# A change to a kernel

A Trainium2 kernel in Tile. Each change is traced through the code before it is run; then its result is given, and at the end why.

## The inputs

From the reference program:

~~~python
kernel_name = 'mk_conv_preact_d2_conv_nhwc64_970ad4'
~~~

The reference program's inputs, by name, type and shape:

~~~text
x: float32 [1, 512, 512, 64]
L0_conv_src_mask: int32 [1, 512]
L0_conv_norm_scale: float32 [64]
L0_conv_norm_bias: float32 [64]
L0_conv_Wl: float32 [64, 128]
L0_conv_bl: float32 [128]
L0_conv_Wr: float32 [64, 128]
L0_conv_br: float32 [128]
L0_conv_Wlg: float32 [64, 128]
L0_conv_blg: float32 [128]
L0_conv_Wrg: float32 [64, 128]
L0_conv_brg: float32 [128]
L0_conv_Wog: float32 [64, 128]
L0_conv_bog: float32 [128]
L0_conv_out_norm_scale: float32 [128]
L0_conv_out_norm_bias: float32 [128]
L0_conv_Wo: float32 [128, 64]
L0_conv_bo: float32 [64]
L1_conv_src_mask: int32 [1, 512]
L1_conv_norm_scale: float32 [64]
L1_conv_norm_bias: float32 [64]
L1_conv_Wl: float32 [64, 128]
L1_conv_bl: float32 [128]
L1_conv_Wr: float32 [64, 128]
L1_conv_br: float32 [128]
L1_conv_Wlg: float32 [64, 128]
L1_conv_blg: float32 [128]
L1_conv_Wrg: float32 [64, 128]
L1_conv_brg: float32 [128]
L1_conv_Wog: float32 [64, 128]
L1_conv_bog: float32 [128]
L1_conv_out_norm_scale: float32 [128]
L1_conv_out_norm_bias: float32 [128]
L1_conv_Wo: float32 [128, 64]
L1_conv_bo: float32 [64]
~~~

## The kernel

This version passes the check below. Parts that the changes do not touch are left out, as marked.

~~~python
from contextlib import ExitStack
import concourse.bass as bass
import concourse.tile as tile
from concourse import mybir
from concourse._compat import with_exitstack
from concourse.masks import make_identity
F32 = mybir.dt.float32
I32 = mybir.dt.int32
AF = mybir.ActivationFunctionType
ALU = mybir.AluOpType
AX = mybir.AxisListType
PSUM = bass.MemoryType.PSUM
DRAM = bass.MemoryType.DRAM
P = 128
WIN = 4
NEAR = 2 * WIN + 1
S = 64
R4 = 4
JC = 128
JW = 24
JU = 8
NU = JC // JU
SUB = 4
LATE = 4
STEP = P - 2 * WIN
AW = S + 3 * WIN
HB = 8
HA = 8
NA = 4
NB = 32
GN_EPS = 1e-5
LN_EPS = 1e-6
_NAMES = [
# ... lines 34 to 36 left out
def col(v: bass.AP) -> bass.AP:
    return v.rearrange("(p o) -> p o", o=1)
def row(v: bass.AP) -> bass.AP:
    return v.rearrange("(o n) -> o n", o=1)
def mid(v: bass.AP, n: int) -> bass.AP:
    p, c = v.shape
    return v.unsqueeze(1).broadcast_to([p, n, c])
def last(v: bass.AP, n: int) -> bass.AP:
    p, c = v.shape
    return v.unsqueeze(2).broadcast_to([p, c, n])
class Chunk:
    def __init__(self, c: int, n: int):
        per = n // JC
        whole = (n // STEP) * per
        self.c, self.odd = c, c % 2
        self.b, cc = divmod(c, per) if c < whole else (n // STEP, 0)
        self.row = STEP * self.b
        self.tail = c == whole
        rows = n - self.row
        self.place = (JC - JW) * self.odd
        if self.tail:
            self.groups = [(self.row, JC * q) for q in range(P // rows)]
            spans = [(q * rows // R4, WIN // R4, rows // R4) for q in range(P // rows)]
        else:
            self.groups = [(self.row + 32 * r, JC * cc) for r in range(4)]
            spans = [(0, WIN // R4 if self.b else 0, (P - WIN) // R4)]
        self.rows = rows if self.tail else P
        self.wide = R4 * sum(hi - lo for _, lo, hi in spans)
        self.at = self.place + (JC - self.wide) * self.odd
        subs = [(k + self.odd) % SUB for k in range(SUB)]
        self.subs = subs
        self.steps = [(s, g) for s in subs for g in range(4)]
        if self.odd:
            self.steps[-4:] = [(0, g) for g in (3, 2, 0, 1)]
        self.units, col = [], self.at
        for q, (base, lo, hi) in enumerate(spans):
            i = lo
            while i < hi:
                ni = 1 if col % JU or i + 1 == hi else 2
                self.units.append((col, ni, base + i, R4 * i, q if self.tail else cc))
                col += ni * R4
                i += ni
        first = self.place + (JC - JW if not self.odd else 0)
        def turn(u):
            if self.tail:
                return 0
            if not self.odd:
                return 0 if u[1] == 1 else 1 if u[0] >= first else 2
            return 3 if JC <= u[0] < JC + JU else 0
        self.units.sort(key=lambda u: (turn(u), u[0]))
# ... lines 87 to 93 left out
):
    nc = tc.nc
    _, L, _, D = x.shape
    H = layers[0]["Wl"].shape[1]
    x, out = x[0], out[0]
    G = D // 2
    chunks = [Chunk(c, L) for c in range(L // STEP * (L // JC) + 1)]
    n_blocks = chunks[-1].b + 1
    const = ctx.enter_context(tc.tile_pool(name="const", bufs=1))
    sm = ctx.enter_context(tc.tile_pool(name="sm", bufs=2))
    dram = ctx.enter_context(tc.tile_pool(name="dram", bufs=1, space=DRAM))
    ps2 = ctx.enter_context(tc.tile_pool(name="ps2", bufs=2, space=PSUM))
    first = ctx.enter_context(ExitStack())
    ps = first.enter_context(tc.tile_pool(name="ps", bufs=3, space=PSUM))
    psa = first.enter_context(tc.tile_pool(name="psa", bufs=1, space=PSUM))
    mid_x = dram.tile([L, L, D], F32, name="mid_x")
    left_of = dram.tile([n_blocks, P, H * AW], F32, name="left_of")
    ident = const.tile([P, P], F32, name="ident")
    make_identity(nc, ident)
    same = const.tile([P, D], F32, name="same")
    nc.vector.tensor_tensor(same, ident[:, :D], ident[:, D:], ALU.add)
    pair = const.tile([P, G], F32, name="pair")
# ... lines 116 to 119 left out
    def one_bank():
        return ps.tile([P, 512], F32, tag="ps", name="bank")
    def two_banks():
        return ps2.tile([P, 1024], F32, tag="ps2", name="banks")
    def rsqrt(o: bass.AP, v: bass.AP, vec=nc.vector, e=nc.vector):
        p, n = v.shape
        t, u = (
            sm.tile([P, 3 * NB], F32, tag=f"rsqrt{i}", name="rsqrt", bufs=1)[:p, :n]
# ... lines 128 to 142 left out
    PARTS = (
# ... lines 144 to 147 left out
    def views(pack: bass.AP) -> dict:
        r, at = {}, 0
        for nm, n in PARTS:
            r[nm] = pack[:, at : at + n]
            at += n
        return r
    def runs(n0: int, n1: int):
        n = n0
        while n < n1:
            r, k = divmod(n, NEAR)
            m = min(NEAR - k, n1 - n)
            yield n - n0, r, k, m
            n += m
    def strided(v: bass.AP, at: int, *dims) -> bass.AP:
        return bass.AP(tensor=v.tensor, offset=v.offset + at, ap=[list(d) for d in dims])
    def fetch_layer(i: int, w: dict, tmp) -> dict:
        def new(nm: str, shape: list, dt=F32):
            f[nm] = tmp.tile(shape, dt, name=f"{nm}_{i}")
            return f[nm]
# ... lines 167 to 193 left out
    def solve_layer(i: int, f: dict, r: dict, tmp, half: bass.AP):
        raw, brow = f["raw"], f["brow"]
        nc.vector.tensor_scalar(brow, brow, 1.0 / D, None, ALU.mult)
        hb = tmp.tile([P, P], F32, tag="hb", name=f"hb{i}")
        nc.vector.tensor_scalar(hb, half, f["nb"], None, ALU.mult)
        aug = tmp.tile([P, 5 * H], F32, tag="aug", name=f"aug{i}")
# ... lines 200 to 210 left out
        tiny = tmp.tile([H, 1], F32, tag="tiny", name=f"tiny{i}")
        nc.vector.tensor_tensor(tiny, osc, osc, ALU.mult)
        nc.vector.tensor_scalar(tiny, tiny, 1e-37, None, ALU.is_lt)
        keep_os = tmp.tile([H, 1], F32, tag="keep_os", name=f"keep_os{i}")
# ... lines 215 to 218 left out
        inv = tmp.tile([H, 1], F32, tag="inv", name=f"inv{i}")
# ... lines 220 to 224 left out
        add = r["add"].rearrange("p (t c) -> p t c", c=D)
        nc.vector.tensor_copy(add[:, 0, :], pb[:, :D])
        mf = tmp.tile([1, L], F32, tag="mf", name=f"mf{i}")
        nc.vector.tensor_copy(mf, f["mi"])
        pm = one_bank()
        mt = tmp.tile([1, L], F32, tag="mt", name=f"mt{i}")
# ... lines 231 to 243 left out
        mq = tmp.tile([P, R4], F32, tag="mqf", name=f"mqf{i}")
# ... lines 245 to 248 left out
    def shifted(i: int, r: dict, tmp):
        add = r["add"].rearrange("p (t c) -> p t c", c=D)
        if i == 0:
            bias = tmp.tile([P, G], F32, name="bias")
            nc.vector.tensor_reduce(
                bias, add[:, 0, :].rearrange("p (g t) -> p g t", t=2), AX.X, ALU.add
            )
            nc.vector.scalar_tensor_tensor(bias, bias, 0.5, total, ALU.mult, ALU.add)
            spread(shift, bias)
        op = ALU.add if i else ALU.subtract
        nc.vector.tensor_tensor(add[:, 0, :], add[:, 0, :], shift, op)
        nc.vector.tensor_copy(add[:, 1, :], add[:, 0, :])
    def spread(o: bass.AP, v: bass.AP):
        nc.vector.tensor_copy(o.rearrange("p (g t) -> p g t", t=2), last(v, 2))
    ga = const.tile([P, D], F32, name="ga")
    gb = const.tile([P, D], F32, name="gb")
    def group_affine(mean: bass.AP, var: bass.AP, pool):
        ve = pool.tile([P, D], F32, name="g_ve")
        nc.vector.tensor_scalar(ve, var, GN_EPS, None, ALU.add)
        rsqrt(ga, ve)
        nc.vector.scalar_tensor_tensor(gb, mean, -1.0, ga, ALU.mult, ALU.mult)
    def input_stats(meanwhile):
        flat = x.rearrange("h w c -> (h w) c").rearrange("(p n) c -> p n c", p=P)
        per = L * L // P
        nt = min(128, per)
        n_t = per // nt
        with tc.tile_pool(name="gnx", bufs=3) as gx, tc.tile_pool(name="gns", bufs=1) as gs:
            st = gs.tile([P, G, n_t, 6], F32, name="gn_st")
            for t in range(n_t):
                xt = gx.tile([P, nt, D], F32, name="gn_x")
                en.sync.dma_start(xt, flat[:, t * nt : (t + 1) * nt, :])
                for g in range(G):
                    en.vector.bn_stats(st[:, g, t, :], xt[:, :, 2 * g : 2 * g + 2])
                meanwhile(t)
            parts = st.rearrange("p g t (s k) -> p g (t s) k", k=3)
            nm = 2 * n_t
            mean = gs.tile([P, G], F32, name="gn_mean")
            own = gs.tile([P, G], F32, name="gn_own")
            between = gs.tile([P, G], F32, name="gn_between")
            off = gs.tile([P, G, nm], F32, name="gn_off")
            nc.vector.tensor_reduce(mean, parts[:, :, :, 1], AX.X, ALU.add)
            nc.vector.tensor_scalar(mean, mean, 1.0 / nm, None, ALU.mult)
            nc.vector.tensor_tensor(off, parts[:, :, :, 1], last(mean, nm), ALU.subtract)
            nc.vector.tensor_reduce(own, parts[:, :, :, 2], AX.X, ALU.add)
            nc.vector.tensor_tensor(off, off, off, ALU.mult)
            nc.vector.tensor_reduce(between, off, AX.X, ALU.add)
            nc.vector.scalar_tensor_tensor(own, own, 1.0 / nt, between, ALU.mult, ALU.add)
            pm = one_bank()
            nc.tensor.matmul(pm[:, :G], lhsT=all_ones, rhs=mean, start=True, stop=True)
            tot = total
            nc.vector.tensor_scalar(tot, pm[:, :G], 1.0 / P, None, ALU.mult)
            dev = gs.tile([P, G], F32, name="gn_dev")
            nc.vector.tensor_tensor(dev, mean, tot, ALU.subtract)
            nc.vector.tensor_tensor(dev, dev, dev, ALU.mult)
            nc.vector.scalar_tensor_tensor(dev, own, 1.0 / nm, dev, ALU.mult, ALU.add)
            pv = one_bank()
            nc.tensor.matmul(pv[:, :G], lhsT=all_ones, rhs=dev, start=True, stop=True)
            var = gs.tile([P, G], F32, name="gn_var")
            nc.vector.tensor_scalar(var, pv[:, :G], 1.0 / P, None, ALU.mult)
            mc = gs.tile([P, D], F32, name="gn_mc")
            vc = gs.tile([P, D], F32, name="gn_vc")
            spread(mc, tot)
            spread(vc, var)
            group_affine(mc, vc, gs)
    pack = const.tile([P, n_pack], F32, name="pack")
    spare = dram.tile([P, n_pack], F32, name="spare")
    w = views(pack)
    class InOrder:
        def __init__(self, engine):
            self.engine = engine
        def __getattr__(self, name: str):
            f = getattr(self.engine, name)
            return lambda *a, **k: tc.keep_in_program_order(f(*a, **k))
    class en:
        tensor, vector, scalar, gpsimd, sync = map(
            InOrder, (nc.tensor, nc.vector, nc.scalar, nc.gpsimd, nc.sync)
        )
    zp = ctx.enter_context(tc.tile_pool(name="zp", bufs=12))
    class Unit:
        def __init__(self, at: int, group: tuple = None, s: int = 0, r: int = 0, near=None):
            self.at, self.group, self.s, self.r, self.near = at, group, s, r, near
    def load(src: bass.AP, u: Unit):
        u.z = zp.tile([P, JU, D], F32, tag="z", name="z")
        if u.near is None:
            i, j = u.group
            en.sync.dma_start(
                u.z.rearrange("p j c -> p (j c)"),
                strided(
                    src, (i * L + j + 32 * u.s) * D, (L * D, 32), (JU * D, 4), (1, JU * D)
                ),
            )
            return
        spans = [(0, u.near, u.near + JU)]
        if u.near + JU > NEAR * R4:
            spans = [(o, u.near, u.near + R4) for o in range(0, JU, R4)]
        for o0, n0, n1 in spans:
            for o, r, k, m in runs(n0, n1):
                z = u.z[:, o0 + o : o0 + o + m, :].rearrange("q m c -> q (m c)")
                at, q0, q1 = r * (L + 1) + k - WIN, 0, P
                pieces = []
                if r == 0 and k < WIN:
                    q0, g = 1, min(m, WIN - k)
                    pieces = [(0, 0, g, 0), (0, g, m, at + g)]
                if r == R4 - 1 and k + m > WIN + 1:
                    q1, g = P - 1, max(0, WIN + 1 - k)
                    end = (P - 1) * R4 * (L + 1) + at
                    pieces = [(P - 1, 0, g, end), (P - 1, g, m, L * L - m)]
                en.sync.dma_start(
                    z[q0:q1],
                    strided(
                        src, (q0 * R4 * (L + 1) + at) * D, (R4 * (L + 1) * D, q1 - q0), (1, m * D)
                    ),
                )
                for q, g0, g1, a in pieces:
                    if g0 < g1:
                        en.sync.dma_start(
                            z[q : q + 1, g0 * D : g1 * D],
                            strided(src, a * D, (D, 1), (1, (g1 - g0) * D)),
                        )
    def affine(u: Unit, engine):
        engine.tensor_tensor(u.z, u.z, mid(ga, JU), ALU.mult)
        engine.tensor_tensor(u.z, u.z, mid(gb, JU), ALU.add)
    def inner_stats(u: Unit, st: bass.AP, k: int):
        en.vector.bn_stats(st[:, k, :], u.z[:, 2 * k : 2 * k + 2, :].rearrange("p t c -> p c t"))
    def inner_norm(u: Unit):
        z = u.z.rearrange("p (k t) c -> p k t c", t=2)
        m = u.mean.unsqueeze(3).broadcast_to([P, JU // 2, 2, D])
        en.gpsimd.tensor_tensor(z, z, m, ALU.subtract)
        en.gpsimd.tensor_tensor(u.z, u.z, last(u.rs, D), ALU.mult)
    def transposed(u: Unit):
        if u.near is None and u.at > NU:
            u.pt = [two_banks().rearrange("c (n x) -> c n x", n=2)[:, :, : JU // 2 * S]]
            halves = [u.pt[0][:, n] for n in range(2)]
        else:
            halves = [one_bank()[:, : JU // 2 * S] for n in range(2)]
            u.pt = [h.unsqueeze(1) for h in halves]
        for k in range(JU // 2):
            for n in range(2):
                part = slice(n * S, (n + 1) * S)
                o = halves[n][:, k * S : (k + 1) * S]
                if u.near is None:
                    o = halves[n].rearrange("c (i k g) -> c k i g", i=16, k=4)[:, k]
                en.tensor.transpose(
                    o, u.z[part, 2 * k : 2 * k + 2, :].rearrange("p j c -> p (j c)"),
                    ident[part, part],
                )
    def kept(u: Unit):
        if u.near is None:
            if u.r == 0:
                zT[u.at // 4] = ztp.tile([P, 4, 512], F32, tag="zT", name="zT")
            u.t = zT[u.at // 4][:, u.r]
            to = u.t.rearrange("c (n x) -> c n x", n=2)
        else:
            u.t = ztg.tile([P, 512], F32, tag="zg", name="zn")
            to = u.t.rearrange("c (k n p) -> c n k p", n=2, p=S)
        for n, pt in enumerate(u.pt):
            v = pt if u.near is None else pt.rearrange("c n (k p) -> c n k p", p=S)
            en.scalar.activation(to[:, n : n + pt.shape[1]], v, AF.Identity, bias=1.0)
        if u.near is None:
            en.sync.dma_start(later[u.at // NU][:, u.s, u.r * 512 : (u.r + 1) * 512], u.t)
    def projected(of, q: int, w: bass.AP):
        pr = two_banks().rearrange("p (e k h) -> p e k h", e=2, k=2)
        for k in range(2):
            for e in range(2):
                part = slice(e * D, (e + 1) * D)
                en.tensor.matmul(
                    pr[:, e, k, :], lhsT=of(part, 2 * q + k), rhs=w[part], start=True, stop=True
                )
        return pr
    class Right:
        def __init__(self, n: int, g: int, at: int):
            self.n, self.g, self.at = n, g, at
    def right(u: Right, q: int, w: dict):
        t = zT[u.n].rearrange("c r (i k g) -> c k g (r i)", k=4, g=4)
        pr = projected(lambda part, k: t[part, k, u.g], q, w["right"])
        pr = pr.rearrange("p e k h -> p (e k) h")
        sg = wk.tile([P, 4, H], F32, tag="sg", name="sg", bufs=2)
        en.scalar.activation(sg, pr[:, :, H:], AF.Sigmoid)
        en.vector.tensor_tensor(
            RO[:, :, u.at + 4 * q : u.at + 4 * q + 4, :],
            pr[:, :, :H].rearrange("p j (h t) -> p h j t", t=2),
            sg.rearrange("p j (h t) -> p h j t", t=2), ALU.mult,
        )
    def left(u: Unit, q: int, w: dict):
        n0 = u.near + 4 * q
        pr = projected(
            lambda part, k: u.t[part].rearrange("c (k p) -> c k p", p=P)[:, k], q, w["left"]
        )
        sg = wk.tile([P, 4, H], F32, tag="sg", name="sg", bufs=2)
        en.scalar.activation(sg, pr.rearrange("p e k h -> p (e k) h")[:, :, H:], AF.Sigmoid)
        sg = sg.rearrange("p (e k) h -> p e k h", e=2)
        near = w["near"][:, n0 : n0 + 4].rearrange("p (k e) -> p e k", e=2).unsqueeze(3)
        en.gpsimd.tensor_tensor(sg, sg, near.broadcast_to([P, 2, 2, H]), ALU.mult)
        side = RO[:, :, JC + 32 : JC + 32 + NEAR * R4 // 2 * 2, :].rearrange("p h j t -> p h (j t)")
        side = side.rearrange("p h (t n) -> p h t n", t=2)
        for e in range(2):
            en.vector.tensor_tensor(
                side[:, :, :, n0 + e : n0 + 4 : 2].rearrange("p h t k -> p k h t"),
                pr[:, e, :, :H].rearrange("p k (h t) -> p k h t", t=2),
                sg[:, e].rearrange("p k (h t) -> p k h t", t=2), ALU.mult,
            )
        for r in range(R4):
            if not n0 < NEAR * (r + 1) <= n0 + 4:
                continue
            for q0, nq, row, a in spots:
                for t in range(2):
                    en.sync.dma_start(
                        strided(
                            left_of, ((row + r) * H + t) * AW + a + r,
                            (R4 * H * AW + R4, nq), (2 * AW, H // 2), (1, NEAR),
                        ),
                        side[q0 : q0 + nq, :, t, NEAR * r : NEAR * (r + 1)],
                    )
    spots = []
    for b in range(n_blocks - 1):
        for e in range(2):
            spots.append(((STEP * b + e * S) // R4, S // R4, b * P + e * S, WIN * e))
    tail = chunks[-1]
    for q in range(len(tail.groups)):
        spots.append((
            tail.row // R4, tail.rows // R4, tail.b * P + q * tail.rows,
            q * tail.rows % S // tail.rows * (tail.rows + WIN),
        ))
    def take_left(c: int, h: int) -> bass.AP:
        A = lp.tile([P, HA, AW], F32, tag="A", name="A")
        en.sync.dma_start(
            A.rearrange("p h a -> p (h a)"),
            left_of[chunks[c].b][:, h * HA * AW : (h + 1) * HA * AW],
        )
        return A
    def mix(c: Chunk, A: bass.AP, h0: int):
        W = c.wide
        m1 = W // 2 if c.tail else S
        m0 = W // 2 if c.tail else W - S + 2 * WIN
        v = m0 + m1 - W
        n = HB if HB * m0 <= 512 else HB // 2
        todo = []
        for h1 in range(h0, h0 + HB, n):
            pb = two_banks()
            ph = [
                pb[:, e * 512 : e * 512 + n * m].rearrange("j (h w) -> j h w", w=m)
                for e, m in enumerate((m0, m1))
            ]
            for h in range(n):
                for e in range(2):
                    part, o = slice(e * S, (e + 1) * S), ph[e][:, h]
                    a = A[part, h1 % HA + h]
                    if c.tail:
                        rhs = a[:, : 2 * (c.rows + WIN)].rearrange("p (q x) -> p q x", q=2)
                        rhs = rhs[:, :, 2 * WIN : c.rows + WIN]
                        o = o.rearrange("j (q x) -> j q x", q=2)
                    else:
                        rhs = a[:, WIN : WIN + m1] if e else a[:, S + 2 * WIN - m0 : S + 2 * WIN]
                    en.tensor.matmul(
                        o, lhsT=RO[part, (h1 + h) // 2, c.place : c.place + JC, h % 2], rhs=rhs,
                        start=True, stop=True,
                    )
            o = RO[:, h1 // 2 : (h1 + n) // 2, c.at : c.at + W, :]
            x, y = (p.rearrange("j (h t) w -> j h w t", t=2) for p in ph)
            en.scalar.copy(o[:, :, :m0], x)
            en.vector.tensor_copy(o[:, :, m0:], y[:, :, v:])
            if v:
                o = o[:, :, m0 - v : m0]
                todo.append((o, o, y[:, :, :v], ALU.add))
            if n < HB:
                en.vector.tensor_tensor(*todo.pop())
        return todo
    class Out:
        def __init__(self, c: Chunk, unit: tuple):
            self.chunk = c
            self.c, self.ni, self.i4, i, self.m = unit
            row, self.j = c.groups[self.m] if c.tail else c.groups[0]
            self.row, self.n_looks = row + i, 2 * self.ni
            self.k = c.units.index(unit)
            self.last = self.k == len(c.units) - 1
    def out_stats(o: Out, st: bass.AP, k: int):
        en.vector.bn_stats(
            st[:, k, :],
            RO[:, :, o.c + 2 * k : o.c + 2 * k + 2, :].rearrange("p h j t -> p h t j"),
        )
    def solve(w: dict, ins: list, outs: list, sti, sto):
        ni, no = len(ins) * JU, R4 * sum(o.ni for o in outs)
        spans = []
        for o in outs:
            n = R4 * o.ni
            if spans and spans[-1][0] == o.m:
                n += spans.pop()[1]
            spans.append((o.m, n))
        v = sm.tile([P, 3 * NB], F32, tag="var", name="var", bufs=1)[:, : ni + no]
        r = sm.tile([P, 3 * NB], F32, tag="rs", name="rs", bufs=3)[:, : ni + no]
        if ni:
            en.vector.tensor_scalar(
                v[:, :ni].rearrange("p (k t) -> p k t", t=2), sti[:, : ni // 2, 2::3],
                1.0 / D, LN_EPS, ALU.mult, ALU.add,
            )
            for n, u in enumerate(ins):
                u.rs = r[:, n * JU : (n + 1) * JU]
        if no:
            at = 0
            for m, n in spans:
                en.vector.tensor_scalar(
                    v[:, ni + at : ni + at + n].rearrange("p (k t) -> p k t", t=2),
                    sto[:, at // 2 : (at + n) // 2, 2::3],
                    w["m2"][:, m : m + 1], LN_EPS, ALU.mult, ALU.add,
                )
                at += n
            nm = sm.tile([P, NB + R4], F32, tag="nm", name="nm")[:, :no]
            en.vector.tensor_scalar(
                nm.rearrange("p (k t) -> p k t", t=2), sto[:, : no // 2, 1::3], -1.0, None,
                ALU.mult,
            )
        rsqrt(r, v, en.vector, en.gpsimd)
        if no:
            ro = r[:, ni:]
            at = 0
            for m, n in spans:
                en.gpsimd.tensor_scalar(
                    ro[:, at : at + n], ro[:, at : at + n], w["m"][:, m : m + 1], None, ALU.mult
                )
                at += n
            en.gpsimd.tensor_tensor(nm, nm, ro, ALU.mult)
            at = 0
            for o in outs:
                n = R4 * o.ni
                o.rs, o.nm = ro[:, at : at + n], nm[:, at : at + n]
                at += n
    def norm(o: Out):
        o.on = onp.tile([P, JU, H], F32, tag="on", name="on")
        for j in range(R4 * o.ni):
            en.scalar.activation(
                o.on[:, j, :].rearrange("p (h t) -> p h t", t=2), RO[:, :, o.c + j, :],
                AF.Identity, bias=o.nm[:, j : j + 1], scale=o.rs[:, j : j + 1],
            )
    def recall(o: Out):
        t = ztg.tile([P, 512], F32, tag="zg", name="zg")
        o.t = t[:, : 256 * o.ni].rearrange("c (s x) -> c s x", s=SUB)
        en.sync.dma_start(o.t, later[o.chunk.c][:, :, o.i4 * S : (o.i4 + o.ni) * S])
    def gates(o: Out, w: dict):
        n = 256 * o.ni
        pgs = [one_bank()[:, :n] for e in range(2)]
        for k in range(4):
            for e, pg in enumerate(pgs):
                part = slice(e * D, (e + 1) * D)
                en.tensor.matmul(
                    pg.rearrange("h (k y s g) -> h k s y g", k=4, s=SUB, g=4)[:, k],
                    lhsT=w["gate"][part],
                    rhs=o.t[part].rearrange("c s (y k g) -> c k s y g", k=4, g=4)[:, k],
                    start=True, stop=True,
                )
        g = gp.tile([H, 1024], F32, tag="gate", name="gate")
        o.g = g[:, : 2 * n]
        to = o.g.rearrange("h (q e k x) -> h e q k x", q=2, e=2, k=2)
        for e, pg in enumerate(pgs):
            en.scalar.activation(
                to[:, e], pg.rearrange("h (q k x) -> h q k x", q=2, k=2), AF.Sigmoid
            )
    def turned(o: Out, w: dict, acc_to):
        ni = o.ni
        pts = [one_bank()[:, : 256 * ni] for n in range(2)]
        for i in range(R4 * ni):
            for n, pt in enumerate(pts):
                part = slice(n * S, (n + 1) * S)
                v = pt.rearrange("h (r y s) -> h y s r", r=JU, s=JU)
                en.tensor.transpose(v[:, i], o.on[part, i, :], ident[part, part])
        z = ZH[o.n % len(ZH)][:, : 512 * ni].rearrange("h (x n s) -> h n x s", n=2, s=JU)
        g = o.g.rearrange("h (x n s) -> h n x s", n=2, s=JU)
        for n, pt in enumerate(pts):
            more = {"accum_out": acc_to(n)} if acc_to else {}
            en.vector.scalar_tensor_tensor(
                z[:, n], pt.rearrange("h (x s) -> h x s", s=JU), w["ob"], g[:, n],
                ALU.add, ALU.mult, **more,
            )
    def rows_of(v: bass.AP, o: Out):
        return strided(
            v, (o.row * L + o.j) * D, (L * D, R4 * o.ni), (JU * D, JC // JU), (1, JU * D)
        )
    def fetch(src: bass.AP, o: Out, w: dict, n: int):
        o.n, o.xr = n, XR[n % len(XR)]
        en.sync.dma_start(o.xr[: o.ni * S], rows_of(src, o))
    def biased(o: Out, w: dict):
        f = o.xr[: o.ni * S].rearrange("p (j c) -> p j c", c=2 * D)
        en.gpsimd.tensor_tensor(f, f, mid(w["add"][: o.ni * S], JU // 2), ALU.add)
    def end(dst: bass.AP, o: Out, w: dict):
        ni = o.ni
        po = one_bank()
        z = ZH[o.n % len(ZH)][:, : 512 * ni].rearrange(
            "h (q t k i x) -> h q k t i x", q=2, t=2, k=2, i=ni
        )
        for r in range(JU):
            q, k, t = r // 4, r // 2 % 2, r % 2
            for i in range(ni):
                en.tensor.matmul(
                    po[i * S : (i + 1) * S, r * D : (r + 1) * D], lhsT=z[:, q, k, t, i],
                    rhs=w["Wo"], start=True, stop=True,
                )
        f = o.xr[: ni * S]
        en.vector.tensor_tensor(f, po[: ni * S], f, ALU.add)
        en.sync.dma_start(rows_of(dst, o), f)
    def sums(o: Out, first: bool, final: bool):
        n = o.ni * S
        for r in range(JU):
            v, t = o.xr[:n, r * D : (r + 1) * D], r % 2
            en.tensor.matmul(
                acc[t * D : (t + 1) * D], lhsT=v, rhs=v,
                start=first and r < 2, stop=final and r >= JU - 2,
            )
    def layer(src: bass.AP, dst: bass.AP, w: dict, stats: bool, then=None):
        n_chunks = len(chunks)
        units, rights, outs, lefts, mixes, looks, slabs = {}, {}, {}, {}, {}, {}, {}
        free = NA * [NU]
        slots = [(10, 6), (11, 6), (12, 6)], [(13, 3), (14, 3), (15, 3), (16, 7)]
        slots += tuple([(n + k, 4) for k in range(4)] for n in (17, 21))
        for ch in chunks:
            c = ch.c
            t0 = (c + 1) * NU + LATE
            for k in range(NU):
                r = k % 4
                units[c * NU + k] = Unit(c * NU + k, group=ch.groups[r], s=ch.subs[k // 4], r=r)
                s, g = ch.steps[k]
                rights[c * NU + LATE + k] = Right(
                    c * SUB + ch.subs.index(s), g, ch.place + s * 32 + g * JU
                )
            ahead_one = len(ch.units) == NU and not ch.tail
            k = t0 + 14 - ahead_one
            own = [Out(ch, u) for u in ch.units]
            for f, o in enumerate(own):
                outs[k + f] = o
            f = 0
            for n, spots_of in enumerate(slots):
                m = 4 + (ahead_one and n == 0)
                todo = [(o, k) for o in own[f : f + m] for k in range(o.n_looks)]
                f += m
                size = 5 if n == 0 and not ahead_one else None
                for at, cap in spots_of:
                    cap = cap if size is None or at == spots_of[-1][0] else size
                    looks.setdefault(t0 + at, []).extend(todo[:cap])
                    todo = todo[cap:]
                assert not todo
            step = [t0 + n for n, k in enumerate((2, 1, 2, 2, 1, 2, 1, 2, 2, 1)) for _ in range(k)]
            for n, t in enumerate(step):
                mixes.setdefault(t, []).append((c, n * HB))
            for h in range(H // HA):
                slabs.setdefault(free[-NA], []).append((c, h))
                free.append(step[(h + 1) * (HA // HB) - 1] + 1)
        for n in range(0, NEAR * R4, JU):
            t = 1 + n // JU * 2
            lefts[t] = Unit(t, near=n)
        first_t, last_t = min(outs), max(outs)
        def inputs(t: int) -> list:
            return [d[t] for d in (units, lefts) if t in d]
        loads, affines, inners = {}, {}, {}
        count = [1, 1, 2, 1, 2, 1, 1, 2, 1, 1, 1, 0, 1, 1, 0, 0]
        ahead = {}
        done = -4 - NU
        for t in range(-7 - NU, n_chunks * NU):
            for _ in range(1 if 0 <= t < NU else count[t % NU]):
                ahead[done + 7] = t
                done += 1
        for t in range(n_chunks * NU):
            for u in inputs(t):
                loads.setdefault(ahead[t] - 2, []).append(u)
                affines.setdefault(ahead[t], []).append(u)
                inners.setdefault(ahead[t] + 1, []).append((t, u))
        early = [u for t in sorted(loads) for u in loads[t] if u.near is None and u.at < 7]
        for u in early:
            load(src, u)
        yield
        A, sti, sto, then_affine, tot = {}, {}, None, [], None
        for t in range(min(loads), last_t + 3):
            if then and t == max(units) + 2:
                then()
            for u in loads.get(t, []):
                if u not in early:
                    load(src, u)
            if t + 1 in outs:
                fetch(src, outs[t + 1], w, t + 1)
            for c, h in slabs.get(t, []):
                A[c, h] = take_left(c, h)
            if t + 2 in outs:
                recall(outs[t + 2])
            looking = []
            for o, k in looks.get(t, []):
                if sto is None:
                    sto = sm.tile([P, NB // 2 + 2, 6], F32, tag="sto", name="sto"), []
                st, os = sto
                if k == 0:
                    os.append(o)
                n = sum(p.n_looks for p in os[:-1])
                looking.append((o, st[:, n : n + o.n_looks, :], k))
            for v in looking[:3]:
                out_stats(*v)
            for u in affines.pop(t, []):
                affine(u, en.vector if u.at < NU + 4 else en.gpsimd)
            if t % 4 == 0 and t > NU:
                then_affine = affines.pop(t + 1, [])
            todo = []
            for at, u in inners.get(t, []):
                key = (at + 1) // 4
                if key not in sti:
                    sti[key] = sm.tile([P, 3 * NB // 4, 6], F32, tag="sti", name="sti", bufs=3), []
                st, us = sti[key]
                n = len(us) * (JU // 2)
                u.mean = st[:, n : n + JU // 2, 1::3]
                todo += [(u, st[:, n : n + JU // 2, :], k) for k in range(JU // 2)]
                us.append(u)
            if t in rights:
                right(rights[t], 0, w)
            for v in looking[3:5]:
                out_stats(*v)
            if t in outs:
                gates(outs[t], w)
            if t in rights:
                right(rights[t], 1, w)
            if t in lefts:
                for q in range(min(JU, NEAR * R4 - lefts[t].near) // 4):
                    left(lefts[t], q, w)
            for u in inputs(t + 2):
                inner_norm(u)
            if t in outs:
                o = outs[t]
                if stats and (tot is None or o.chunk is not tot[0]):
                    tot = o.chunk, sm.tile([H, 2 * NU], F32, tag="tot", name="tot")
                    en.vector.memset(tot[1], 0.0)
                i = 2 * o.k
                turned(o, w, (lambda n: tot[1][:, i + n : i + n + 1]) if stats else None)
                if stats and o.last:
                    en.vector.tensor_reduce(
                        whole[:, o.chunk.c : o.chunk.c + 1], tot[1], AX.X, ALU.add
                    )
            for u in inputs(t + 1):
                transposed(u)
                kept(u)
            if t in outs:
                biased(outs[t], w)
            for v in looking[5:]:
                out_stats(*v)
            for v in todo:
                inner_stats(*v)
            if t - 1 in outs:
                end(dst, outs[t - 1], w)
            if stats and t - 2 in outs:
                sums(outs[t - 2], t - 2 == first_t, t - 2 == last_t)
            if t % 4 == 0:
                st, us = sti.pop((t + 4) // 4, (None, []))
                so, os = sto or (None, [])
                sto = None
                for u in then_affine:
                    affine(u, en.gpsimd)
                then_affine = []
                if us or os:
                    solve(w, us, os, st, so)
            if t + 1 in outs:
                norm(outs[t + 1])
            both = []
            for c, h0 in mixes.get(t, []):
                both += mix(chunks[c], A[c, h0 // HA], h0)
            for args in both:
                en.vector.tensor_tensor(*args)
    class Slices:
        def __init__(self, t: bass.AP):
            self.t, self.at = t.rearrange("p j h -> p (j h)"), 0
        def tile(self, shape: list, dtype, name: str, tag: str = None) -> bass.AP:
            n = shape[1] * (shape[2] if len(shape) > 2 else 1)
            v = self.t[:, self.at : self.at + n]
            self.at += n
            return v.rearrange("p (i c) -> p i c", i=shape[1]) if len(shape) > 2 else v
    def mid_stats(sm):
        sums = sm.tile([P, 2], F32, tag="t_sums", name="t_sums")
        sq = sm.tile([P, D], F32, tag="t_sq", name="t_sq")
        every = sm.tile([H, 1], F32, tag="t_all", name="t_all")
        nc.vector.tensor_reduce(every, whole, AX.X, ALU.add)
        ps_sum = one_bank()
        nc.tensor.matmul(ps_sum[:D, :1], lhsT=w["Wo"], rhs=every, start=True, stop=True)
        nc.vector.memset(sums, 0.0)
        nc.vector.tensor_copy(sums[:D, 0:1], ps_sum[:D, :1])
        for t in range(2):
            part = slice(t * D, (t + 1) * D)
            nc.vector.tensor_tensor(sq[part], acc[part], ident[part, part], ALU.mult)
        nc.vector.tensor_reduce(sums[:, 1:2], sq, AX.X, ALU.add)
        rhs = sm.tile([P, 2, D], F32, tag="t_rhs", name="t_rhs")
        for i in range(2):
            nc.vector.tensor_scalar(rhs[:, i, :], same, sums[:, i : i + 1], None, ALU.mult)
        ones = sm.tile([P, P], F32, tag="t_ones", name="t_ones")
        nc.vector.memset(ones, 1.0)
        pm = one_bank()[:, : 2 * D]
        nc.tensor.matmul(
            pm, lhsT=ones, rhs=rhs.rearrange("p i c -> p (i c)"), start=True, stop=True
        )
        ev = sm.tile([P, 2 * D], F32, tag="t_ev", name="t_ev")
        nc.vector.tensor_copy(ev, pm)
        var = sm.tile([P, D], F32, tag="t_var", name="t_var")
        nc.vector.tensor_tensor(var, ev[:, :D], ev[:, :D], ALU.mult)
        nc.vector.tensor_tensor(var, ev[:, D:], var, ALU.subtract)
        nc.vector.tensor_scalar(var, var, 0.0, None, ALU.max)
        group_affine(ev[:, :D], var, sm)
    two = layer(mid_x, out, w, False)
    one = layer(x, mid_x, w, True, lambda: next(two))
    with tc.tile_pool(name="setup", bufs=1) as tmp:
        all_ones = tmp.tile([P, P], F32, name="all_ones")
        nc.vector.memset(all_ones, 1.0)
        ones_row = tmp.tile([1, P], F32, name="ones_row")
        nc.vector.memset(ones_row, 1.0)
        shift = tmp.tile([P, D], F32, name="shift")
        total = tmp.tile([P, G], F32, name="total")
        half = tmp.tile([P, P], F32, name="half")
# ... lines 854 to 856 left out
        nothing = tmp.tile([P, H * AW // 2], F32, name="nothing")
        nc.gpsimd.memset(nothing, 0.0)
        got = [fetch_layer(i, v, tmp) for i, v in enumerate(layers)]
        later_pack = tmp.tile([P, n_pack], F32, name="later_pack")
        def meanwhile(t: int):
            if t in (7, 11):
                i = int(t == 11)
                solve_layer(i, got[i], (w, views(later_pack))[i], tmp, half)
        input_stats(meanwhile)
        next(one)
        for b in range(n_blocks):
            for i in range(2):
                en.sync.dma_start(
                    left_of[b][:, i * H * AW // 2 : (i + 1) * H * AW // 2], nothing
                )
        for i, r in enumerate((w, views(later_pack))):
            shifted(i, r, tmp)
        nc.scalar.dma_start(spare, later_pack)
    keep = ctx.enter_context(tc.tile_pool(name="keep", bufs=1))
    RO = keep.tile([P, H // 2, 2 * JC - JW, 2], F32, name="RO")
    XR = [keep.tile([P, JU * D], F32, name=f"XR{i}") for i in range(4)]
    ZH = [keep.tile([H, 1024], F32, name=f"ZH{i}") for i in range(2)]
    whole = keep.tile([H, len(chunks)], F32, name="whole")
    acc = psa.tile([P, 512], F32, name="acc")[:, :D]
    zT = {}
    later = dram.tile([len(chunks), P, SUB, 2048], F32, name="later")
    ztp = ctx.enter_context(tc.tile_pool(name="ztp", bufs=2))
    ztg = ctx.enter_context(tc.tile_pool(name="ztg", bufs=2))
    lp = ctx.enter_context(tc.tile_pool(name="lp", bufs=NA))
    wk = ctx.enter_context(tc.tile_pool(name="wk", bufs=3))
    onp = ctx.enter_context(tc.tile_pool(name="onp", bufs=1))
    gp = ctx.enter_context(tc.tile_pool(name="gp", bufs=1))
    next(one, None)
    nc.sync.dma_start(pack, spare)
    mid_stats(Slices(onp.tile([P, JU, H], F32, tag="on", name="on")))
    first.close()
    ps = ctx.enter_context(tc.tile_pool(name="ps_all", bufs=4, space=PSUM))
    next(two, None)
_INS = ["x"] + [f"L{i}_conv_{n}" for i in range(2) for n in _NAMES]
def build(arrays):
    import concourse.bacc as _bacc
    nc = _bacc.Bacc("TRN2", target_bir_lowering=False, num_devices=1)
    aps = {}
    for name in _INS:
        a = arrays[f"in_{name}_dram"]
        aps[name] = nc.dram_tensor(
            f"in_{name}_dram", a.shape, mybir.dt.from_np(a.dtype), kind="ExternalInput"
        ).ap()
    out = nc.dram_tensor("out_0_dram", aps["x"].shape, F32, kind="ExternalOutput").ap()
    layers = [{n: aps[f"L{i}_conv_{n}"] for n in _NAMES} for i in range(2)]
    with tile.TileContext(nc) as tc:
        tile_two_banded_layers(tc, aps["x"], layers, out)
    return nc
def kernel(**inputs):
    import numpy as _np
    from concourse.bass_utils import run_bass_kernel_spmd as _run
    arrays = {f"in_{n}_dram": _np.ascontiguousarray(inputs[n]) for n in _INS}
    nc = build(arrays)
    r = _run(nc, [arrays], core_ids=[0])
    return r.results[0]["out_0_dram"]
~~~

## The check

Each version is built for the chip and then run in the instruction-level simulator with its race detector on. The run must end, and the outputs must be finite and agree with the reference within bounds. A version can fail by a data race, a semaphore race, a deadlock, NaN or inf, wrong values, a read of memory that it has not written, or a refusal by the build. The simulator fills memory that was never written with NaN and refuses most reads of bytes that still belong to an earlier tile. Tile gives a tile its slot at its first write; tiles of one tag take their slots in the order in which the code first writes them, while other ready work may be reordered; a deadlock over slots is found when the kernel is built.

## Change 1, to the kernel above

~~~diff
--- before.py
+++ after.py
@@ -425,9 +425,8 @@
         sg = wk.tile([P, 4, H], F32, tag="sg", name="sg", bufs=2)
         en.scalar.activation(sg, pr[:, :, H:], AF.Sigmoid)
         en.vector.tensor_tensor(
-            RO[:, :, u.at + 4 * q : u.at + 4 * q + 4, :],
-            pr[:, :, :H].rearrange("p j (h t) -> p h j t", t=2),
-            sg.rearrange("p j (h t) -> p h j t", t=2), ALU.mult,
+            RO[:, :, u.at + 4 * q : u.at + 4 * q + 4],
+            pr[:, :, :H].rearrange("p j h -> p h j"), sg.rearrange("p j h -> p h j"), ALU.mult,
         )
     def left(u: Unit, q: int, w: dict):
         n0 = u.near + 4 * q
@@ -439,26 +438,23 @@
         sg = sg.rearrange("p (e k) h -> p e k h", e=2)
         near = w["near"][:, n0 : n0 + 4].rearrange("p (k e) -> p e k", e=2).unsqueeze(3)
         en.gpsimd.tensor_tensor(sg, sg, near.broadcast_to([P, 2, 2, H]), ALU.mult)
-        side = RO[:, :, JC + 32 : JC + 32 + NEAR * R4 // 2 * 2, :].rearrange("p h j t -> p h (j t)")
-        side = side.rearrange("p h (t n) -> p h t n", t=2)
+        side = RO[:, :, JC + 32 : JC + 32 + NEAR * R4]
         for e in range(2):
             en.vector.tensor_tensor(
-                side[:, :, :, n0 + e : n0 + 4 : 2].rearrange("p h t k -> p k h t"),
-                pr[:, e, :, :H].rearrange("p k (h t) -> p k h t", t=2),
-                sg[:, e].rearrange("p k (h t) -> p k h t", t=2), ALU.mult,
+                side[:, :, n0 + e : n0 + 4 : 2].rearrange("p h k -> p k h"), pr[:, e, :, :H],
+                sg[:, e], ALU.mult,
             )
         for r in range(R4):
             if not n0 < NEAR * (r + 1) <= n0 + 4:
                 continue
             for q0, nq, row, a in spots:
-                for t in range(2):
-                    en.sync.dma_start(
-                        strided(
-                            left_of, ((row + r) * H + t) * AW + a + r,
-                            (R4 * H * AW + R4, nq), (2 * AW, H // 2), (1, NEAR),
-                        ),
-                        side[q0 : q0 + nq, :, t, NEAR * r : NEAR * (r + 1)],
-                    )
+                en.sync.dma_start(
+                    strided(
+                        left_of, (row + r) * H * AW + a + r,
+                        (R4 * H * AW + R4, nq), (AW, H), (1, NEAR),
+                    ),
+                    side[q0 : q0 + nq, :, NEAR * r : NEAR * (r + 1)],
+                )
     spots = []
     for b in range(n_blocks - 1):
         for e in range(2):
@@ -500,11 +496,11 @@
                     else:
                         rhs = a[:, WIN : WIN + m1] if e else a[:, S + 2 * WIN - m0 : S + 2 * WIN]
                     en.tensor.matmul(
-                        o, lhsT=RO[part, (h1 + h) // 2, c.place : c.place + JC, h % 2], rhs=rhs,
+                        o, lhsT=RO[part, h1 + h, c.place : c.place + JC], rhs=rhs,
                         start=True, stop=True,
                     )
-            o = RO[:, h1 // 2 : (h1 + n) // 2, c.at : c.at + W, :]
-            x, y = (p.rearrange("j (h t) w -> j h w t", t=2) for p in ph)
+            o = RO[:, h1 : h1 + n, c.at : c.at + W]
+            x, y = ph
             en.scalar.copy(o[:, :, :m0], x)
             en.vector.tensor_copy(o[:, :, m0:], y[:, :, v:])
             if v:
@@ -519,12 +515,12 @@
             self.c, self.ni, self.i4, i, self.m = unit
             row, self.j = c.groups[self.m] if c.tail else c.groups[0]
             self.row, self.n_looks = row + i, 2 * self.ni
-            self.k = c.units.index(unit)
+            self.k, self.done = c.units.index(unit), 0
             self.last = self.k == len(c.units) - 1
     def out_stats(o: Out, st: bass.AP, k: int):
         en.vector.bn_stats(
             st[:, k, :],
-            RO[:, :, o.c + 2 * k : o.c + 2 * k + 2, :].rearrange("p h j t -> p h t j"),
+            RO[:, :, o.c + 2 * k : o.c + 2 * k + 2],
         )
     def solve(w: dict, ins: list, outs: list, sti, sto):
         ni, no = len(ins) * JU, R4 * sum(o.ni for o in outs)
@@ -572,11 +568,13 @@
                 n = R4 * o.ni
                 o.rs, o.nm = ro[:, at : at + n], nm[:, at : at + n]
                 at += n
-    def norm(o: Out):
-        o.on = onp.tile([P, JU, H], F32, tag="on", name="on")
-        for j in range(R4 * o.ni):
+    def norm(o: Out, n: int):
+        if o.done == 0:
+            o.on = onp.tile([P, JU, H], F32, tag="on", name="on")
+        for j in range(o.done, min(o.done + n, R4 * o.ni)):
+            o.done += 1
             en.scalar.activation(
-                o.on[:, j, :].rearrange("p (h t) -> p h t", t=2), RO[:, :, o.c + j, :],
+                o.on[:, j, :], RO[:, :, o.c + j],
                 AF.Identity, bias=o.nm[:, j : j + 1], scale=o.rs[:, j : j + 1],
             )
     def recall(o: Out):
@@ -735,13 +733,10 @@
                     os.append(o)
                 n = sum(p.n_looks for p in os[:-1])
                 looking.append((o, st[:, n : n + o.n_looks, :], k))
-            for v in looking[:3]:
-                out_stats(*v)
             for u in affines.pop(t, []):
                 affine(u, en.vector if u.at < NU + 4 else en.gpsimd)
             if t % 4 == 0 and t > NU:
                 then_affine = affines.pop(t + 1, [])
-            todo = []
             for at, u in inners.get(t, []):
                 key = (at + 1) // 4
                 if key not in sti:
@@ -749,14 +744,30 @@
                 st, us = sti[key]
                 n = len(us) * (JU // 2)
                 u.mean = st[:, n : n + JU // 2, 1::3]
-                todo += [(u, st[:, n : n + JU // 2, :], k) for k in range(JU // 2)]
+                for k in range(JU // 2):
+                    inner_stats(u, st[:, n : n + JU // 2, :], k)
                 us.append(u)
+            def stats_of(n: int):
+                for _ in range(min(n, len(looking))):
+                    out_stats(*looking.pop(0))
+            def mixed(n: int):
+                for c, h0 in mixes.get(t, [])[n : n + 1]:
+                    adds = mix(chunks[c], A[c, h0 // HA], h0)
+                    stats_of(1)
+                    for args in adds:
+                        en.vector.tensor_tensor(*args)
+            out = outs.get(t)
+            if out:
+                norm(out, 2)
+                gates(out, w)
+                norm(out, 2)
+            stats_of(2)
+            mixed(0)
+            if out:
+                norm(out, JU)
             if t in rights:
                 right(rights[t], 0, w)
-            for v in looking[3:5]:
-                out_stats(*v)
-            if t in outs:
-                gates(outs[t], w)
+            mixed(1)
             if t in rights:
                 right(rights[t], 1, w)
             if t in lefts:
@@ -764,26 +775,22 @@
                     left(lefts[t], q, w)
             for u in inputs(t + 2):
                 inner_norm(u)
-            if t in outs:
-                o = outs[t]
-                if stats and (tot is None or o.chunk is not tot[0]):
-                    tot = o.chunk, sm.tile([H, 2 * NU], F32, tag="tot", name="tot")
+            if out:
+                if stats and (tot is None or out.chunk is not tot[0]):
+                    tot = out.chunk, sm.tile([H, 2 * NU], F32, tag="tot", name="tot")
                     en.vector.memset(tot[1], 0.0)
-                i = 2 * o.k
-                turned(o, w, (lambda n: tot[1][:, i + n : i + n + 1]) if stats else None)
-                if stats and o.last:
+                i = 2 * out.k
+                turned(out, w, (lambda n: tot[1][:, i + n : i + n + 1]) if stats else None)
+                if stats and out.last:
                     en.vector.tensor_reduce(
-                        whole[:, o.chunk.c : o.chunk.c + 1], tot[1], AX.X, ALU.add
+                        whole[:, out.chunk.c : out.chunk.c + 1], tot[1], AX.X, ALU.add
                     )
             for u in inputs(t + 1):
                 transposed(u)
                 kept(u)
-            if t in outs:
-                biased(outs[t], w)
-            for v in looking[5:]:
-                out_stats(*v)
-            for v in todo:
-                inner_stats(*v)
+            if out:
+                biased(out, w)
+            stats_of(NB)
             if t - 1 in outs:
                 end(dst, outs[t - 1], w)
             if stats and t - 2 in outs:
@@ -798,12 +805,7 @@
                 if us or os:
                     solve(w, us, os, st, so)
             if t + 1 in outs:
-                norm(outs[t + 1])
-            both = []
-            for c, h0 in mixes.get(t, []):
-                both += mix(chunks[c], A[c, h0 // HA], h0)
-            for args in both:
-                en.vector.tensor_tensor(*args)
+                norm(outs[t + 1], 3)
     class Slices:
         def __init__(self, t: bass.AP):
             self.t, self.at = t.rearrange("p j h -> p (j h)"), 0
@@ -873,7 +875,7 @@
             shifted(i, r, tmp)
         nc.scalar.dma_start(spare, later_pack)
     keep = ctx.enter_context(tc.tile_pool(name="keep", bufs=1))
-    RO = keep.tile([P, H // 2, 2 * JC - JW, 2], F32, name="RO")
+    RO = keep.tile([P, H, 2 * JC - JW], F32, name="RO")
     XR = [keep.tile([P, JU * D], F32, name=f"XR{i}") for i in range(4)]
     ZH = [keep.tile([H, 1024], F32, name=f"ZH{i}") for i in range(2)]
     whole = keep.tile([H, len(chunks)], F32, name="whole")
@@ -887,8 +889,8 @@
     onp = ctx.enter_context(tc.tile_pool(name="onp", bufs=1))
     gp = ctx.enter_context(tc.tile_pool(name="gp", bufs=1))
     next(one, None)
+    mid_stats(Slices(onp.tile([P, JU, H], F32, tag="on", name="on")))
     nc.sync.dma_start(pack, spare)
-    mid_stats(Slices(onp.tile([P, JU, H], F32, tag="on", name="on")))
     first.close()
     ps = ctx.enter_context(tc.tile_pool(name="ps_all", bufs=4, space=PSUM))
     next(two, None)
~~~

### Trace

1. The hunks, in order.
 - `right`: RO indexed [P, H, col].
 - `left`: `side` becomes RO columns 160..196, with one DMA per spot instead of two.
 - `mix`: lhsT `RO[part, h1 + h, ...]`; `x, y = ph`.
 - `Out`: gains `done`.
 - `out_stats`: plain slice of RO.
 - `norm`: takes a count; tag `on`.
 - `layer`: `inner_stats` moved early; `stats_of` and `mixed` added; `gates`, mixes and norms moved; variable `out`.
 - RO shape.
 - `mid_stats` placed before the reload of `pack`.

2. Layout. `RO` was [P, 64, 232, 2] and is now [P, 128, 232], the same 29696 elements per partition. The old channel was 2h+t, and the new index is that channel. In `right` the destination is [P,128,4], and both sources are "p j h -> p h j", also [P,128,4]. One input is in PSUM and one in SBUF, which agrees with the Trainium skill's limit of one PSUM tensor input for VectorE. In `mix`, `o[:, :, :m0]` is [P,n,m0] against x [P,n,m0]; with W=120, m0=64, m1=64 and v=8, `o[:, :, m0:]` has width 56 and `y[:, :, v:]` has width 56. With W=124, m0=68, n=4, v=8, both are 56. Shapes agree.

3. Does `bn_stats` still separate the two columns? `sto[..., 2::3]` takes an even-position and an odd-position result. The old order was h, t, j with j innermost; the new [P,128,2] has j innermost too. Even positions remain column 2k, odd ones 2k+1, 256 elements in all.

4. `left`. The destination `side[:, :, n0+e : n0+4 : 2]` turned to p k h is [P,2,128], and `pr[:, e, :, :H]` and `sg[:, e]` are [P,2,128]. The DMA's DRAM side was offset t*AW with step 2*AW over 64, and is now step AW over 128: the same addresses. Most spots have nq=16, so 16*128=2048 runs of 9 elements, far below 65,535 per engine; partitions stay in dim 0.

5. Could a mix or right now overwrite a column before `norm` reads it? Formerly `norm(outs[t+1])` ended before mixes of t. Now 3 columns go at the end of t-1, then 2, 2 and the rest in t. For ni=2, 3+2+2=7 are read before `mixed(0)` and the eighth just after; all precede `right(rights[t], 0)`.
 Take an even chunk with b=0, t0 its mix start: W=124, units 0,8,..,112 (ni 2) and 120 (ni 1). Sorting puts 120, 104, 112 first, at t0+13, +14, +15, then 0, 8, .. from t0+16. Rights of the next odd chunk at k=12..15 use (0,3),(0,2),(0,0),(0,1): columns 128, 120, 104, 112 at t0+12..15. Thus 120 is overwritten at t0+13, 104 at t0+14, 112 at t0+15, each in the iteration of its own out and after the full norm. From t0+16 rights of chunk c+2 write 0, 8, .. in the iterations of outs 0, 8, ... The last, column 96, is at t0+28 for both. Exact, and closed by `norm(out, JU)` standing before `right`.

6. An odd chunk, b=0: at=108, units 108, 112, 120, 136, .., 224, 128 from t0+13. Rights of c+1 at t0+12..15 write 96, 104, 112, 120: 108 is read at t0+13 when 104..112 is overwritten, then 112, 120. Rights of c+2 begin with s=1: 136 at t0+16, .., 224 at t0+27, and (0,3)=128 at t0+28; outs match each. For W=120 there are 15 units from t0+14, and 136 again falls at t0+16.

7. Mix against the unread eighth column: mixes of c+1 run at t0+16..t0+25. If c is even they write 108..232 at the widest, while outs from t0+16 are columns 0..104. If c is odd they write 0..124, while outs are at 128 and above. Disjoint. Does mix before right(t) lose an input? Rights of c end at t0-1 and its mix begins at t0. Rights of c+1 reach the shared strip only at t0+12, after mix ends at t0+9.

8. Looks moved behind rights: with no mix only 2 looks precede `right`, against 3 before. At t0+10..12 rights write 216, 224, 128 (c even) or 80, 88, 96 (c odd), none in columns being looked at then (c even stays below 124, c odd is 108 upward). At t0+13..16 the looks for b=0 even cover 16..48, with rights at 120, 104, 112, 0. Later looks cover 48..104 at t0+17..24 while rights trail at 8..72. Odd: 152..184 at t0+13..16, later 184..232 and 128, rights trailing from 136 to 200. `stats_of(NB)` drains the list before `solve`.

9. `inner_stats` early: a unit due at `ahead[t]` gets `affine` then, or at the end of the preceding multiple of four; its stats are at `ahead[t] + 1`, so the scaled data is there. `sti` is allocated just ahead and solved at the end of the iteration.

10. Slots. `on` has one buffer: the new tile is first written at the end of t by `norm(outs[t + 1], 3)`, after `turned(out)` of t has read the old. `nm` has two: the tile of the solve at t0+12 serves outs up to t0+17, and is reused at t0+20. `rs` with three lives longer. `recall(outs[t + 2])` needs the `zg` slot freed by `gates` of t; between them no sync DMA is inserted, so no cycle. In `mixed`, adds finish before the following `right` takes banks, so ps2 always frees an earlier tile.

11. Tail: W=112, m0=m1=56, v=0, `mix` returns an empty list, no adds. At most two mixes fall on one t, which `mixed(0)` and `mixed(1)` cover; the mixes of neighbouring chunks, 16 apart and 10 long, do not meet. `out` is local to `layer`; the outer `out` reaches it as `dst`.

12. `mid_stats` before `pack` reload: it reads `w["Wo"]` with `whole`, accumulated from the first layer's ZH. Now Wo is the first layer's, the one `end` applied, so the product is the sum being estimated. The reload overwrites `pack` after that matmul, an order Tile tracks. Nothing else there reads layer-two parameters.

13. Weighing: partly hidden lines (`rsqrt`, `solve_layer`, `fetch_layer`) are untouched. The riskiest access is the late norm of RO columns shared with rights; `norm(out, JU)` ahead of `right(rights[t], 0, w)` closes it. No fault found; the forecast is a pass.

Verdict before the run: it passes the check (chance of passing: 88 in 100).

### Result

The version passed the check. It also gave the right result on a Trainium2 chip.

## Why change 1 passed

A near version deadlocked:

~~~text
DeadlockException: Deadlock detected!
Tile banks_10451 (needed by I-10452, InstMatmult from kernel.py::321) is waiting for a slot of tag 'ps2' of pool 'ps2' (bufs=2); all of that tag's slots are held by banks_10403, banks_10432.
If the tiles on a line above must be live at the same time, raise bufs= for their tag or give some of them another tag.
  line 917, in kernel: nc = build(arrays)
  line 910, in build: with tile.TileContext(nc) as tc:
~~~

From that version to this one:

~~~diff
--- before.py
+++ after.py
@@ -753,6 +753,8 @@
             def mixed(n: int):
                 for c, h0 in mixes.get(t, [])[n : n + 1]:
-                    adds.extend(mix(chunks[c], A[c, h0 // HA], h0))
-            adds = []
+                    adds = mix(chunks[c], A[c, h0 // HA], h0)
+                    stats_of(1)
+                    for args in adds:
+                        en.vector.tensor_tensor(*args)
             out = outs.get(t)
             if out:
@@ -764,5 +766,4 @@
             if out:
                 norm(out, JU)
-            stats_of(1)
             if t in rights:
                 right(rights[t], 0, w)
@@ -770,6 +771,4 @@
             if t in rights:
                 right(rights[t], 1, w)
-            for args in adds:
-                en.vector.tensor_tensor(*args)
             if t in lefts:
                 for q in range(min(JU, NEAR * R4 - lefts[t].near) // 4):
~~~

The riskiest place is the pair of `ps2` slots (`bufs=2` in the code), now shared by `mix` and the two `right` calls in between.

For W=120, `m0`=64 and 8*64=512, so `n`=8. One bank pair serves the mix, and its last reader is the add returned in `todo`. For W=124, `n`=4 and `todo.pop()` runs the adds inside `mix`; the tail has `v`=0.

The near version used `adds.extend(...)` and ran the adds after `right(rights[t], 1, w)`. In an iteration with two mixes, both slots then wait for adds, while the second `right` needs a third tile. Its multiply stands before the adds on VectorE, and `InOrder` keeps program order: a cycle.

The message names `banks_10403` and `banks_10432` as holders and a matmul as waiter, but no functions; the two mixes and the second `right` are the likely owners. One W=120 mix issues 16 matmuls and two copies, which with one id for the tile itself makes the 19 steps from 10432 to 10451.

The line that holds is `for args in adds:` inside `mixed`, ahead of the next `two_banks()`. In the kernel before the change, the mixes closed the iteration and their adds followed with no third `ps2` tile in between: two mixes held at most the two slots. The rule comes from the code and the message.

The trace in hindsight. Step 10 decided it: "adds finish before the following `right` takes banks" is the line the near version lacked, though the step did not count the slots for two mixes in one iteration.

Step 7 is false in "only at t0+12": the strip is columns 104..127, and rights of c+1 first reach it at t0+13 (120 for even c, 104 for odd c); at t0+12 they write 128 or 96. The conclusion stands.

Step 9 is false in "solved at the end of the iteration": `solve` runs only when `t % 4 == 0`, and one `sti` tile collects the units of one key over several iterations.

The column schedules of steps 5, 6 and 8 recount correctly. Step 12 rests on the left-out `PARTS` (lines 144 to 147) for `Wo` being part of `pack`. The result settles the slot doubts and, by the chip run, the output.

To carry over. When accumulation steps that read a two-slot PSUM tile are moved among other users of its tag on an in-order engine, count the tiles whose last reader is still unissued at each new allocation, taking the iteration with the most of them.
